# A change to a kernel

A Trainium2 kernel in Tile for eight cores. Each change is traced through the code before it is run; then its result is given, and at the end why.

## The inputs

From the reference program:

~~~python
kernel_name = 'mk_sandwich_d1_jaxref_r8_477394'
~~~

The reference program's inputs, by name, type and shape, before any split over the cores:

~~~text
L0_attn_x: bfloat16 [1, 2048, 256]
L0_attn_w_qkv: bfloat16 [256, 768]
L0_attn_w_o: bfloat16 [256, 256]
L0_ffn_ln_w: bfloat16 [256]
L0_ffn_ff_ln_w: bfloat16 [256]
L0_ffn_wq: bfloat16 [256, 2048]
L0_ffn_wk: bfloat16 [256, 512]
L0_ffn_wv: bfloat16 [256, 512]
L0_ffn_wo: bfloat16 [2048, 256]
L0_ffn_gate_w: bfloat16 [256, 8]
L0_ffn_w1: bfloat16 [8, 256, 896]
L0_ffn_w3: bfloat16 [8, 256, 896]
L0_ffn_w2: bfloat16 [8, 896, 256]
~~~

## The kernel

This version passes the check below. Parts that the changes do not touch are left out, as marked.

~~~python
import numpy as np
from contextlib import ExitStack
import concourse.bass as bass
import concourse.tile as tile
from concourse import mybir, masks
FP = mybir.dt.float32
BF = mybir.dt.bfloat16
HF = mybir.dt.float16
I32 = mybir.dt.int32
AF = mybir.ActivationFunctionType
OP = mybir.AluOpType
AX = mybir.AxisListType
GROUPS = [list(range(8))]
L1_SHIFT = -2.0
L1_MEAN, L1_HI = 2.0 ** -12, 1e9
L2_SHIFT = (-20.0, -65.0, -80.0)
L2_LO, L2_HI = 1e-30, 1e35
EPS = 1e-5
# ... lines 19 to 24 stand in the diff
    pos = (8 * np.arange(256)[None, :] + np.arange(8)[:, None]).astype(np.float32)
    inv1 = (1.0 / 10000.0 ** (np.arange(0, 16, 2, dtype=np.float32) / 16)).astype(np.float32)
    f1 = inv1[(np.arange(128) % 16) % 8]
    a1 = (pos[:, None, :] * f1[None, :, None]).astype(np.float32)
    t1 = np.stack([np.cos(a1), np.sin(a1)], axis=2)
    inv2 = (1000000.0 ** (-np.arange(0, 128, 2, dtype=np.float32) / 128)).astype(np.float32)
    f2 = inv2[np.arange(128) % 64]
    a2 = (pos[:, None, :] * f2[None, :, None]).astype(np.float32)
    sg = np.where(np.arange(128) < 64, 1.0, -1.0).astype(np.float32)[None, :, None]
    t2 = np.stack([np.cos(a2), np.sin(a2) * sg], axis=2)
    r = np.arange(128) // 16
    ik = np.arange(128) % 16
    m = np.zeros((8, 128, 4, 16), np.float32)
    for c in range(8):
        iq = np.arange(16)[None, :]
        ok = (ik[:, None] < iq) | ((ik[:, None] == iq) & (r[:, None] <= c))
        m[c] = np.where(ok, 0.0, -60000.0)[:, None, :]
    hm = (np.arange(128)[:, None] // 16 == np.arange(8)[None, :]).astype(np.float32)
    kg = (128 * np.arange(4)[:, None, None] + np.arange(8)[None, :, None] + 8 * np.arange(16)[None, None, :]).reshape(-1)
    kg = np.broadcast_to(kg, (128, 512))
# ... lines 45 to 56 stand in the diff
    hmd = nc.inline_tensor(hm, name="hm_tab")
    kgd = nc.inline_tensor(kg, name="key_tab")
    qgd = nc.inline_tensor(qg, name="query_tab")
    with ExitStack() as st:
        const = st.enter_context(tc.tile_pool(name="const", bufs=1))
        work = st.enter_context(tc.tile_pool(name="work", bufs=2))
        wpool = st.enter_context(tc.tile_pool(name="wts", bufs=NR))
        dram = st.enter_context(tc.tile_pool(name="dram", bufs=1, space=bass.MemoryType.DRAM))
        psA = st.enter_context(tc.tile_pool(name="psA", bufs=1, space=bass.MemoryType.PSUM))
        six = {}
        def banks(*pools):
            if "st" in six:
                six["st"].close()
            six["st"] = ExitStack()
            six["n"] = six.get("n", 0) + 1
            for (k, n) in pools:
                six[k] = six["st"].enter_context(tc.tile_pool(name=f"ps{k}{six['n']}", bufs=n,
# ... lines 74 to 80 stand in the diff
        def pS(shape, dt=FP, name="s"):
            return six["S"].tile(shape, dt, name=name, tag="S")
        def pG(shape, dt=FP, name="g"):
            return six["G"].tile(shape, dt, name=name, tag="G")
        def pY(shape, dt=FP, name="y"):
            return psA.tile(shape, dt, name=name, tag="y")
        K1r = [kt_([128, 8, 256], HF, f"K1r{t}") for t in range(2)]
        K2r = [kt_([128, 8, 512], HF, f"K2r{t}") for t in range(2)]
        V1h = [kt_([128, 8, 272], HF, f"V1h{t}") for t in range(2)]
        V2h = [kt_([128, 8, 512], HF, f"V2h{t}") for t in range(2)]
        oall = [dram.tile([128, 8, 256], BF, name="oall0"), kt_([128, 8, 256], BF, "oall1")]
        fgr = const.tile([128, 8, 2], HF, name="fgr")
        opened = ExitStack()
        cc = opened.enter_context(tc.collective(
            replica_groups=GROUPS, sems=13,
            shared_outs=[x[:] for x in K1r + K2r + V1h + V2h + oall + [fgr]]))
# ... lines 97 to 104 left out
        xo = kt_([128, 2, 256], BF, "xo")
        xv = ins["L0_attn_x"][0, :, :].rearrange("(t p c) d -> p t (c d)", p=128, c=8)
        nc.sync.dma_start(out=xo[:], in_=xv[:, :, bass.ds(pid * 256, 256)])
        wqkv = kt_([128, 2, 768], BF, "wqkv")
        nc.scalar.dma_start(out=wqkv[:], in_=ins["L0_attn_w_qkv"][:, :].rearrange("(k p) n -> p k n", p=128))
        rt1 = kt_([128, 2, 256], FP, "rt1")
        nc.sync.dma_start(out=rt1[:], in_=t1d[bass.ds(pid, 1), :, :].rearrange("o p (a i) -> p (o a) i", a=2))
        hmt = kt_([128, 8], FP, "hmt")
        nc.scalar.dma_start(out=hmt[:], in_=hmd[:, :])
        parity = kt_([128, 2], FP, "parity")
        nc.vector.tensor_reduce(out=parity[:], in_=hmt[:].rearrange("p (j two) -> p two j", two=2), axis=AX.X, op=OP.add)
        qx = [kt_([128, 2, 8, 128], HF, f"qx{t}") for t in range(2)]
        mask = kt_([128, 4, 16], HF, "mask")
        nc.sync.dma_start(out=mask[:], in_=mkd[bass.ds(pid, 1), :, :, :].rearrange("o p a i -> p (o a) i"))
        qgt = kt_([128, 8], FP, "qgt")
        nc.sync.dma_start(out=qgt[:], in_=qgd[bass.ds(pid, 1), :, :].rearrange("o p a -> p (o a)"))
        ident = kt_([128, 128], HF, "ident")
        masks.make_identity(nc, ident[:])
        identf = kt_([128, 128], FP, "identf")
        masks.make_identity(nc, identf[:])
        ones = kt_([128, 1], BF, "ones")
        nc.vector.memset(ones[:], 1.0)
# ... lines 127 to 136 left out
        def rsqrt_act(var_ap, nm):
# ... lines 138 to 140 left out
            nc.vector.reciprocal(r[:], t[:])
# ... lines 142 to 148 left out
        def transpose2(src, dst, pool, scale=None):
# ... lines 150 to 186 left out
        def proj1(t, col0, dst, behind=None, tag=None):
            if tag is None:
                pp = [p([128, 2, 128], FP, "pp") for p in (pS, pG)]
            else:
                pt = psA.tile([128, 2, 2, 128], FP, name="pp", tag=tag)
                pp = [pt[:, i, :, :] for i in range(2)]
# ... lines 193 to 199 left out
            ts = slice(t * 128, (t + 1) * 128)
# ... lines 201 to 206 left out
        qT1 = [kt_([128, 2, 128], HF, f"qT1{t}") for t in range(2)]
# ... lines 208 to 217 left out
        kT1, vaugs = [], []
        VPAT = "R (k i) f -> S (R i) k f"
        K1h = []
        def load_k1(t):
            K1 = kt_([128, 2, 8, 8, 16], HF, f"K1h{t}")
            K1h.append(K1)
            arrive(t, K1r[t][:])
            for m in range(2):
                c = nc.vector.tensor_copy(K1[:, m, :, :, :].rearrange("p k r i -> p r k i"),
                                          K1r[t][:, :, m * 128:(m + 1) * 128].rearrange("p r (k i) -> p r k i", i=16))
            return c
        for t in range(2):
            vaug = kt_([128, 16, 17], HF, f"vaug{t}")
            nc.vector.memset(vaug[:, :, 16:17], 1.0)
            kT = kt_([128, 256], HF, f"kT1{t}")
            kT1.append(kT)
            c = proj1(t, 256, kT[:].rearrange("p (m i) -> p m i", m=2), hold[0] if t else None, "y" if t else None)
            bcast(t, K1r[t][:], kT[:], "R p f -> S p R f")
            pv = pS([128, 256], FP, "pv")
            for k in range(2):
                nc.tensor.matmul(pv[:], lhsT=xnT[t][:, k, :], rhs=wqkv[:, k, 512:768], start=(k == 0), stop=(k == 1))
            nc.scalar.copy(vaug[:, :, 0:16], pv[:].rearrange("p (h d) -> p h d", d=16))
            vaugs.append(vaug)
            bcast(2 + t, V1h[t][:], vaug[:].rearrange("p h c -> p (h c)"), VPAT)
            if t == 0:
                proj1(t, 0, qT1[t][:], c)
                q0 = expand_q(0)
                with tc.issue_after(q0.ins):
                    hold = [load_k1(0)]
        wu = pG([128, 512], FP, "wu")
        for i in range(5):
            nc.tensor.matmul(wu[:], lhsT=xnT[1][:, 0, :], rhs=wrot[:, 0, :], start=True, stop=True)
        proj1(1, 0, qT1[1][:], c, "acc")
        expand_q(1)
        arrive(2, V1h[0][:])
        load_k1(1)
        arrive(3, V1h[1][:])
        thr = kt_([128, 2], FP, "thr")
        nc.gpsimd.tensor_scalar(thr[:], qgt[:].rearrange("p (t c) -> p t c", c=4)[:, :, 0], 1.0, L1_MEAN, OP.add, OP.mult)
        def wload(d, i):
            tc.add_manual_dep(nc.sync.dma_start(out=d, in_=i).ins, hold[0].ins.name,
                              mybir.DependencyInfo(mybir.DependencyClass.Sync, mybir.DependencyReason.DATA),
                              reason="behind an exchange of keys")
        wo1 = kt_([128, 2, 256], BF, "wo1")
        wload(wo1[:], ins["L0_attn_w_o"][:, :].rearrange("(k p) n -> p k n", p=128))
        rt2 = kt_([128, 2, 256], HF, "rt2")
        wload(rt2[:], t2d[bass.ds(pid, 1), :, :].rearrange("o p (a i) -> p (o a) i", a=2))
        lnw = kt_([128, 2], BF, "lnw")
        ffw = kt_([128, 2], BF, "ffw")
        with nc.allow_non_contiguous_dma(reason="tiny"):
            wload(lnw[:], ins["L0_ffn_ln_w"][:].rearrange("(k p) -> p k", p=128))
            wload(ffw[:], ins["L0_ffn_ff_ln_w"][:].rearrange("(k p) -> p k", p=128))
        wk2 = kt_([128, 2, 512], BF, "wk2")
        wq2 = kt_([128, 2, 2048], BF, "wq2")
        def load_qk2(dst, key, c):
            sg_ = work.tile([128, 2, 512], BF, name="wstage")
            wload(sg_[:], ins[key][:, c * 512:(c + 1) * 512].rearrange("(k p) n -> p k n", p=128))
# ... lines 275 to 279 left out
        load_qk2(wq2, "L0_ffn_wq", 0)
        wv2 = kt_([128, 2, 512], BF, "wv2")
        wload(wv2[:], ins["L0_ffn_wv"][:, :].rearrange("(k p) n -> p k n", p=128))
        gw = kt_([128, 2, 8], BF, "gw")
        wload(gw[:], ins["L0_ffn_gate_w"][:, :].rearrange("(k p) n -> p k n", p=128))
        lnf = kt_([128, 2], FP, "lnf")
        nc.vector.tensor_scalar(lnf[:], lnw[:], (1.0 + EPS) ** -0.5, None, OP.mult)
        fff = kt_([128, 2], FP, "fff")
# ... lines 288 to 299 stand in the diff
            W[e] = (ab[:, 0, :, :], ab[:, 1, :, :], c)
        Ss, Ps = {}, {}
        def steps(n, qk, ex, av, ahead=3, lag=1):
            for i in range(min(ahead, n)):
                q = qk(i)
                if i == 0:
                    yield q
            for i in range(n):
# ... lines 308 to 312 left out
                yield q
            for i in range(max(0, n - lag), n):
                av(i)
        def some(g, n):
            for _ in range(n):
                q = next(g)
            return q
        def rest(g):
            for _ in g:
                pass
# ... lines 323 to 345 left out
        def att1(t):
            O = []
            chunks = [(kt, m) for kt in range(8 * (t + 1)) for m in range(2)]
            last = 8 * (t + 1) - 1
            def qk(n):
                kt, m = chunks[n]
                q0 = q_lo(t, kt)
                S = pS([128, 8, 128], FP, "S1")
                diag = kt >= 8 * t
                for h0 in (0, 4):
                    q = nc.tensor.matmul(S[:, h0:h0 + 4, q0:128],
                                         lhsT=K1h[kt // 8][:, m, kt % 8, :, :].rearrange("p r i -> p (r i)"),
                                         rhs=qx[t][:, m, h0:h0 + 4, q0:128], start=True, stop=not diag,
                                         skip_group_check=True)
                    if diag:
                        nc.tensor.matmul(S[:, h0:h0 + 4, q0:q0 + 16], lhsT=ident[:], rhs=mask[:], start=False, stop=True,
# ... lines 362 to 370 left out
            def av(n):
                kt, m = chunks[n]
                P = Ps.pop((t, n))
                if n == 0:
                    O.append(psA.tile([128, 16, 17], FP, name="o1", tag="acc"))
# ... lines 376 to 380 left out
        kgt = kt_([128, 512], HF, "kgt")
        def safe_rows(lhsT, kchunk, scale, qg4, av, l_out):
            def scores(c):
                S = pS([128, 512], FP, "Sx")
                nc.tensor.matmul(S[:], lhsT=lhsT, rhs=kchunk(c), start=True, stop=True)
                sm = work.tile([128, 512], FP, name="sm", tag="wstage")
                nc.vector.tensor_scalar(sm[:], kgt[:], qg4[:, c:c + 1], -1e30, OP.is_gt, OP.mult)
                nc.vector.tensor_tensor(sm[:], sm[:], S[:], OP.add)
                return sm
            mx = work.tile([128, 4], FP, name="mx")
            for c in range(4):
                nc.vector.reduce_max(out=mx[:, c:c + 1], in_=scores(c)[:], axis=AX.X)
            nm = work.tile([128, 1], FP, name="nm")
            nc.vector.reduce_max(out=nm[:], in_=mx[:], axis=AX.X)
            nc.vector.tensor_scalar(nm[:], nm[:], -scale, None, OP.mult)
            l4 = work.tile([128, 4], FP, name="l4")
            for c in range(4):
                P = Pring[2 * c][:].rearrange("p h q -> p (h q)")
                nc.scalar.activation(P, scores(c)[:], AF.Exp, scale=scale, bias=nm[:], accum_out=l4[:, c:c + 1])
                pt = pS([128, 4, 128], HF, "ptx")
                for kt in range(4):
                    nc.tensor.transpose(pt[:, kt, :], P[:, kt * 128:(kt + 1) * 128], ident[:])
                PT = Pring[2 * c + 1][:]
                nc.vector.tensor_copy(PT, pt[:])
                for kt in range(4):
                    av(c * 4 + kt, PT[:, kt, :])
            nc.vector.reduce_sum(out=l_out, in_=l4[:], axis=AX.X)
# ... lines 408 to 414 left out
        xp = kt_([128, 2, 256], FP, "xp")
# ... lines 416 to 419 left out
        K2h = [None, None]
        QT = [None, None]
# ... lines 422 to 431 left out
        def rope4(dst, w, h0, hT, t, on_act, pool):
# ... lines 433 to 443 left out
            ts = slice(t * 128, (t + 1) * 128)
# ... lines 445 to 449 left out
        def chain(t, O, on_act, pool, safe=None):
            if safe is not None:
                at = safe
            else:
                l = O[:, :, 16]
                rl = work.tile([128, 16], FP, name="rl1")
                nc.vector.reciprocal(rl[:], l)
                at = work.tile([128, 256], HF, name="at")
# ... lines 458 to 482 left out
            last = rope4(kT2[:], wk2, 0, hT, t, on_act, pool)
# ... lines 484 to 500 left out
        def rope_q(t, g, on_act, pool):
            return rope4(QT[t][:, 4 * g:4 * g + 4, :], wq2, 4 * g, hTs[t], t, on_act, pool)
# ... lines 503 to 513 left out
        scale2 = 1.0 / float(np.sqrt(128.0))
        held = []
        def wo_add(t, g, OT, rl, leave=False):
            for j in range(2):
                pw = (pS if t else pG)([128, 2, 256], FP, "pw")
                for h in range(2):
                    nc.tensor.matmul(pw[:, h, :], lhsT=OT[:, 2 * j + h, :], rhs=wo2[:, 4 * g + 2 * j + h, :],
                                     start=True, stop=True)
                for h in range(2):
                    def add(j=j, h=h, pw=pw):
                        nc.vector.scalar_tensor_tensor(xp[:, t, :], pw[:, h, :], rl[:, 2 * j + h:2 * j + h + 1],
                                                       xp[:, t, :], OP.mult, OP.add)
                    if leave and j:
                        held.append((0, add))
                    else:
                        add()
        def att2(t):
# ... lines 531 to 534 left out
            def qk(n):
                g, kt = divmod(n, nk)
                q0 = q_lo(t, kt)
                S = pS([128, 4, 128], FP, "S2")
# ... lines 539 to 548 left out
            def ex(n):
# ... lines 550 to 552 left out
                S = Ss.pop(n)
                cuts = [(0, 16, 0), (16, 128, 1)] if t == 0 and kt == 0 else [(q0, 128, t + 1)]
                for (a0, a1, i) in cuts:
                    nc.scalar.activation(P[:, :, a0:a1], S[:, :, a0:a1], AF.Exp, scale=scale2, bias=L2_SHIFT[i])
                Ps[n] = P
                if t == 0:
                    a = acc.setdefault(g, [])
                    if g in (0, 3) or kt < 3:
                        a.append(P)
                    elif kt == 3:
                        p2, a[2] = a[2], work.tile([128, 4, 128], BF, name="aP")
                        nc.gpsimd.memset(a[2][:, :, 0:32], 0.0)
                        nc.gpsimd.tensor_copy(a[2][:, :, 32:48], p2[:, :, 32:48])
                        nc.gpsimd.tensor_tensor(a[2][:, :, 48:128], p2[:, :, 48:128], P[:, :, 48:128], OP.add)
                    else:
                        nc.gpsimd.tensor_tensor(a[2][:, :, q0:128], a[2][:, :, q0:128], P[:, :, q0:128], OP.add)
                    return
                if kt == 0:
                    acc[g] = [work.tile([128, 4, 128], BF, name="aL", tag="wstage"), None, P]
                a = acc[g]
                if kt == 1:
                    nc.vector.tensor_tensor(a[0][:, :, q0:128], a[2][:, :, q0:128], P[:, :, q0:128], OP.add)
                    if q0:
                        nc.vector.tensor_copy(a[0][:, :, 0:q0], a[2][:, :, 0:q0])
                elif kt in pool_kt:
                    if kt == pool_kt[0]:
                        a[2] = P
                    elif kt == pool_kt[1]:
                        a[1] = work.tile([128, 4, 128], BF, name="aP")
# ... lines 582 to 585 left out
                        nc.gpsimd.tensor_tensor(a[1][:, :, q0:128], a[2][:, :, q0:128], P[:, :, q0:128], OP.add)
                    else:
                        nc.gpsimd.tensor_tensor(a[1][:, :, q0:128], a[1][:, :, q0:128], P[:, :, q0:128], OP.add)
                elif kt > 1:
                    nc.vector.tensor_tensor(a[0][:, :, q0:128], a[0][:, :, q0:128], P[:, :, q0:128], OP.add)
            def av(n):
                g, kt = divmod(n, nk)
                q0 = q_lo(t, kt)
                if kt == 0:
                    O2[g] = psA.tile([128, 4, 128], FP, name="o2", tag=("y", "acc")[g % 2])
                P = Ps.pop(n)
                nc.tensor.matmul(O2[g][:, :, q0:128], lhsT=V2h[kt // 8][:, kt % 8, g * 128:(g + 1) * 128],
# ... lines 598 to 600 left out
                elif n == 4 * nk - 1:
                    finish(g)
            def finish(g):
                OT = work.tile([128, 4, 128], BF, name="OT")
                nc.scalar.copy(OT[:], O2[g][:])
                pl = pS([128, 4], FP, "pl")[:]
                for h in range(4):
                    parts = acc[g] if t == 0 else acc[g][:2]
                    for (i, a) in enumerate(parts):
                        nc.tensor.matmul(pl[:, h:h + 1], lhsT=a[:, h, :], rhs=ones[:], start=(i == 0),
                                         stop=(i == len(parts) - 1))
                rl = work.tile([128, 4], FP, name="rl2")
                nc.vector.reciprocal(rl[:], pl)
                ge = work.tile([128, 4], FP, name="ge")
                nc.vector.tensor_scalar(ge[:], pl, L2_LO, None, OP.is_ge)
                nc.vector.scalar_tensor_tensor(okl[:, t, 4 * g:4 * g + 4], pl, L2_HI, ge[:], OP.is_le, OP.mult)
                wo_add(t, g, OT, rl, t == 1 and g == 3)
            return steps(4 * nk, qk, ex, av)
# ... lines 619 to 624 stand in the diff
            ms = work.tile([128, 1], FP, name="ms2")
            nc.vector.scalar_tensor_tensor(ms[:], mve[:, 0:1], mve[:, 0:1], mve[:, 1:2], OP.mult, OP.add)
            r, pw = rsqrt(ms[:], "e", EPS, True)
# ... lines 628 to 633 stand in the diff
            htf = work.tile([128, 2, 128], FP, name="htf", bufs=1)
            for k in range(2):
                nc.scalar.activation(htb[:, k, t, :], p[:, k, :], AF.Copy, scale=fff[:, k:k + 1])
                nc.vector.tensor_scalar(htf[:, k, :], p[:, k, :], fff[:, k:k + 1], None, OP.mult)
            yield
            pg = pool([128, 8], FP, "pg")
            for k in range(2):
                nc.tensor.matmul(pg[:], lhsT=htf[:, k, :], rhs=gwf[:, k, :], start=(k == 0), stop=(k == 1))
            lg = work.tile([128, 8], FP, name="lg")
            nc.vector.tensor_copy(lg[:], pg[:])
            top = work.tile([128, 8], FP, name="top")
            nc.vector.max(out=top[:], in_=lg[:])
            th = work.tile([128, 1], FP, name="th")
            nc.vector.tensor_tensor(th[:], top[:, 0:1], top[:, 1:2], OP.subtract)
            nc.scalar.activation(th[:], th[:], AF.Tanh, scale=0.5)
            g2 = work.tile([128, 1], FP, name="g2")
            nc.vector.tensor_scalar(g2[:], th[:], -0.5, 0.5, OP.mult, OP.add)
            s1 = work.tile([128, 8], FP, name="s1")
            nc.vector.tensor_scalar(s1[:], lg[:], top[:, 0:1], th[:], OP.is_ge, OP.mult)
            s2 = work.tile([128, 8], FP, name="s2")
# ... lines 654 to 659 stand in the diff
        def moe_steps(items, pool, ahead, silu, nxt, left=None):
            fch = [(e, ts, f0, min(2 // len(ts), 7 - f0)) for (e, ts) in items for f0 in range(0, 7, 2 // len(ts))]
            Y = {}
            late0 = []
            if left is None:
                held[:], late0 = [], held[:]
            late = [(LATE0 + i, add) for (i, (_, add)) in enumerate(late0)]
            def gu(n):
                e, ts, f0, nf = fch[n]
                p = pool([128, 2, 256], FP, "gu")
                w = 128 * len(ts)
                for a in range(2):
                    for f in range(nf):
# ... lines 673 to 679 stand in the diff
            def act(n):
                e, ts, f0, nf = fch[n]
                p = Ss.pop(n)
                w = 128 * len(ts) * nf
                sg = work.tile([128, 256], BF, name="sg" if silu else "sgt", bufs=3 if silu else 2)
                if silu:
                    nc.scalar.activation(sg[:, 0:w], p[:, 0, 0:w], AF.Silu)
                else:
                    th = work.tile([128, 256], FP, name="tg", tag="rp", bufs=2)
                    nc.scalar.activation(th[:, 0:w], p[:, 0, 0:w], AF.Tanh, scale=0.5)
                    nc.vector.scalar_tensor_tensor(sg[:, 0:w], th[:, 0:w], 1.0, p[:, 0, 0:w], OP.add, OP.mult)
                ac = work.tile([128, 256], BF, name="ac", bufs=3)
                c = nc.vector.tensor_tensor(ac[:, 0:w], p[:, 1, 0:w], sg[:, 0:w], OP.mult)
                Ps[n] = ac
                if late and n >= late[0][0]:
                    with ExitStack() as es:
                        if late0:
                            late0.pop()
                            es.enter_context(tc.issue_after(c.ins))
                        late.pop(0)[1]()
            def down(n):
                e, ts, f0, nf = fch[n]
                ac = Ps.pop(n)
                for (i, t) in enumerate(ts):
                    if f0 == 0:
                        Y[e, t] = psA.tile([128, 256], FP, name="ye", tag=("y", "acc")[(i + turn[0]) % 2])
                    for f in range(nf):
# ... lines 707 to 713 stand in the diff
                                                           xp[:, t, :], OP.mult, OP.add)
                        late.append((n + 4, add))
                if f0 + nf == 7:
                    nxt(e)
            yield from steps(len(fch), gu, act, down, ahead=ahead)
            if left is None:
                for (_, add) in late:
                    add()
            else:
                left += late
        ob = kt_([128, 2, 256], BF, "ob")
        def final_ln(t):
            mvf = work.tile([128, 2], FP, name="mvf")
            bn(xp[:, t, :], mvf[:])
            r = rsqrt_act(mvf[:, 1:2], "f") if t else rsqrt(mvf[:, 1:2], "f")
            yf = work.tile([128, 256], FP, name="yf", tag="rp")
            nc.vector.tensor_scalar(yf[:], xp[:, t, :], mvf[:, 0:1], None, OP.subtract)
            nc.vector.scalar_tensor_tensor(ob[:, t, :], yf[:], r[:], x1[:, t, :], OP.mult, OP.add)
        ch = chain(0, O1[0], False, pY)
        next(ch)
        for c in range(1, 4):
            with tc.issue_after(hold[1].ins):
                load_qk2(wq2, "L0_ffn_wq", c)
        with tc.issue_after(some(a1, 7).ins):
            next(ch)
        with tc.issue_after(some(a1, 1).ins):
            rest(ch)
        for g in range(4):
            rope_q(0, g, False, pY)
        some(a1, 22)
# ... lines 744 to 746 left out
        next(a2)
        rest(a1)
        banks(("S", 4), ("G", 2))
        ch = chain(1, O1b[0], True, pG)
        next(ch)
        with tc.issue_after(some(a2, 14).ins):
            next(ch)
        with tc.issue_after(some(a2, 2).ins):
            rest(ch)
        load_kv2(1)
        for e in range(NR):
            load_expert(e)
        rope_q(1, 0, True, pG)
        rest(a2)
        ro = route(0, pG)
        with tc.issue_after(next(ro).ins):
            order_k2(1, range(2, 4), nc.gpsimd)
        a2 = att2(1)
        some(a2, 7)
        with tc.issue_after(hold[0].ins):
            q1 = rope_q(1, 1, True, pG)
        with tc.issue_after(some(a2, 11).ins), tc.issue_after(q1.ins):
            next(ro)
        with tc.issue_after(some(a2, 4).ins):
            rest(ro)
        some(a2, 3)
        rope_q(1, 2, True, pG)
        some(a2, 16)
        rope_q(1, 3, True, pG)
        rest(a2)
# ... lines 777 to 784 stand in the diff
        ro = route(1, pG)
        next(ro)
        with tc.issue_after(some(mo, 4 - LATE0).ins):
            next(ro)
# ... lines 789 to 818 stand in the diff
                              in_=oall[1][p0:p1])
        opened.close()
        def gather(dst, src, pattern="R p f -> S p R f"):
            with tc.collective(replica_groups=GROUPS, sems=1, shared_outs=[dst]) as c:
                n = c.remote_dma_broadcast_einops(dst, src, remote_sem=c.sems[0], repeat=pattern,
                                                   sizes={"k": 8} if "k" in pattern else None)
                c.wait_inc(c.sems[0], n, acquire=[dst])
        kall = dram.tile([128, 8, 512], HF, name="kall")
        kall1 = dram.tile([128, 8, 256], HF, name="kall1")
        def safe_kv2(t, kT2, v2):
            gather(kall[:], kT2[:].rearrange("p g i -> p (g i)"))
            gather(V2h[t][:], v2[:], VPAT)
            K2 = kt_([128, 4, 8, 8, 16], HF, f"K2h{t}")
            for g in range(4):
                for kt in range(8):
# ... lines 834 to 903 stand in the diff
~~~

## The check

Each version is built for the chip and then run in the instruction-level simulator with its race detector on. The run must end, and the outputs must be finite and agree with the reference within bounds. A version can fail by a data race, a semaphore race, a deadlock, NaN or inf, wrong values, a read of memory that it has not written, or a refusal by the build. The simulator fills memory that was never written with NaN and refuses most reads of bytes that still belong to an earlier tile. Tile gives a tile its slot at its first write; tiles of one tag take their slots in the order in which the code first writes them, while other ready work may be reordered; a deadlock over slots is found when the kernel is built. The race detector takes semaphore waits and drains, with what follows from them, as order. Queue order serves between TensorE's matmuls and transposes, except in the row-tile case below; on another engine it does not order a compute instruction's write after an earlier compute instruction's read, whatever the distance. It also counts as data races, when nothing orders them, two engines on one PSUM bank and 32-partition quadrant, reads included; two matmuls from different row tiles of one tiling mode into one bank and quadrant; and two Pool instructions in which different Q7 cores both read or both write the same 16 partitions, the cores being counted from each operand's start partition. A wait on an engine's compute instruction covers its earlier compute instructions. Most reads of SBUF or PSUM bytes last written under another tensor's name are refused, padding included.

## Change 1, to the kernel above

~~~diff
--- before.py
+++ after.py
@@ -19,6 +19,7 @@
 LATE0 = 0
 PIECES = ((9, 0, 32), (11, 32, 80), (12, 80, 128))
 NR = 4
+SP, CAP = 4, 128
 def input_shard_spec():
     return {}
 def _tables():
@@ -45,12 +46,15 @@
     qg = (8 * (np.arange(128)[None, :, None, None] + 128 * np.arange(2)[None, None, :, None])
           + np.arange(8)[:, None, None, None] - 512 * np.arange(4)[None, None, None, :]).reshape(8, 128, 8)
     c_ = np.ascontiguousarray
-    return (c_(t1.reshape(8, 128, 512).astype(np.float32)), c_(t2.reshape(8, 128, 512).astype(np.float16)),
+    tri = np.stack([np.triu(np.ones((128, 128)), 1), np.ones((128, 128)),
+                    np.broadcast_to(np.arange(128) - 1000.0, (128, 128))], axis=1)
+    return (c_(tri.astype(np.float16)), c_(t1.reshape(8, 128, 512).astype(np.float32)), c_(t2.reshape(8, 128, 512).astype(np.float16)),
             c_(m.astype(np.float16)), c_(hm), c_(kg.astype(np.float16)), c_(qg.astype(np.float32)))
 def kernel(tc, ins, outs):
     nc = tc.nc
     out = outs[0]
-    t1, t2, mk, hm, kg, qg = _tables()
+    tri_, t1, t2, mk, hm, kg, qg = _tables()
+    trid = nc.inline_tensor(tri_, name="place_tab")
     t1d = nc.inline_tensor(t1, name="rope1_tab")
     t2d = nc.inline_tensor(t2, name="rope2_tab")
     mkd = nc.inline_tensor(mk, name="mask_tab")
@@ -74,7 +78,7 @@
                                                               space=bass.MemoryType.PSUM))
         banks(("S", 4), ("G", 2))
         st.callback(lambda: six["st"].close())
-        TAG = dict(K1r0="kr", K1r1="kr1", wo2="kr", K1h0="kh0", K2h1="kh0",
+        TAG = dict(w13x="K2r1", w2x="K2r0", perm="P4", yes="P4", sps="qx1", permw="P5", permT="P6", hg="P7", K1r0="kr", K1r1="kr1", wo2="kr", K1h0="kh0", K2h1="kh0",
                    kgt="kr1", kT21="kT20", v21="v20", qx0="qx0", qx1="qx1", QT1="qx0", wqkv="QT0", wrot="wv2", rt1="wk2")
         def kt_(shape, dt, name):
             return const.tile(shape, dt, name=name, tag=TAG.get(name, name))
@@ -288,12 +292,18 @@
         nc.vector.tensor_copy(fff[:], ffw[:])
         gwf = kt_([128, 2, 8], FP, "gwf")
         nc.vector.tensor_copy(gwf[:], gw[:])
+        tri = kt_([128, 3, 128], HF, "tri")
+        wload(tri[:], trid[:, :, :])
         wo2 = kt_([128, 16, 256], BF, "wo2")
         wload(wo2[:], ins["L0_ffn_wo"][:, :].rearrange("(k p) n -> p k n", p=128))
         W = {}
-        def load_expert(e):
-            ab = wpool.tile([128, 2, 2, 896], BF, name="w13")
-            c = wpool.tile([128, 7, 256], BF, name="w2")
+        def load_expert(e, extra=False):
+            if extra:
+                ab = kt_([128, 2, 2, 896], BF, "w13x")
+                c = kt_([128, 7, 256], BF, "w2x")
+            else:
+                ab = wpool.tile([128, 2, 2, 896], BF, name="w13")
+                c = wpool.tile([128, 7, 256], BF, name="w2")
             wload(ab[:, 0, :, :], ins["L0_ffn_w1"][e, :, :].rearrange("(k p) n -> p k n", p=128))
             wload(ab[:, 1, :, :], ins["L0_ffn_w3"][e, :, :].rearrange("(k p) n -> p k n", p=128))
             wload(c[:], ins["L0_ffn_w2"][e, :, :].rearrange("(k p) n -> p k n", p=128))
@@ -619,6 +629,7 @@
         htb = kt_([128, 2, 2, 128], BF, "htb")
         we = kt_([128, 2, 8], FP, "we")
         weh = kt_([128, 2, 8], FP, "weh")
+        hnb = kt_([128, 2, 256], HF, "hnb")
         def route(t, pool):
             mve = work.tile([128, 2], FP, name="mve")
             bn(xp[:, t, :], mve[:])
@@ -628,6 +639,7 @@
             yield pw
             hn = work.tile([128, 256], FP, name="hn", bufs=1)
             nc.vector.tensor_scalar(hn[:], xp[:, t, :], r[:], None, OP.mult)
+            nc.gpsimd.tensor_copy(hnb[:, t, :], hn[:])
             p = pool([128, 2, 128], FP, "tpf")
             for k in range(2):
                 nc.tensor.transpose(p[:, k, :], hn[:, k * 128:(k + 1) * 128], identf[:])
@@ -654,6 +666,53 @@
             nc.vector.tensor_scalar(s2[:], lg[:], top[:, 1:2], g2[:], OP.is_ge, OP.mult)
             nc.vector.tensor_tensor(we[:, t, :], s1[:], s2[:], OP.add)
             nc.vector.tensor_scalar(weh[:, t, :], we[:, t, :], 0.5, None, OP.mult)
+        sparse = {}
+        def place(pool, fg):
+            n = 8 - SP
+            m = work.tile([128, 2, n], HF, name="mh")
+            nc.vector.tensor_scalar(m[:], we[:, :, SP:], 0.0, None, OP.is_gt)
+            pp = pool([128, 3, n], FP, "pos")
+            for (i, a, t, first, last) in ((0, 0, 0, True, True), (1, 1, 0, True, False), (1, 0, 1, False, True),
+                                           (2, 1, 0, True, False), (2, 1, 1, False, True)):
+                q = nc.tensor.matmul(pp[:, i, :], lhsT=tri[:, a, :], rhs=m[:, t, :], start=first, stop=last)
+            ps = work.tile([128, 2, n], FP, name="place")
+            nc.vector.scalar_tensor_tensor(ps[:], m[:], -1000.0, pp[:, 0:2, :], OP.mult, OP.add)
+            perm = kt_([128, 2, n, 128], HF, "perm")
+            pw = kt_([128, 2, n, 128], HF, "permw")
+            for t in range(2):
+                for e in range(n):
+                    nc.vector.tensor_scalar(perm[:, t, e, :], tri[:, 2, :], ps[:, t, e:e + 1], None, OP.is_equal)
+            mx = work.tile([128, 1], FP, name="mx")
+            nc.vector.tensor_reduce(out=mx[:], in_=pp[:, 2, :], axis=AX.X, op=OP.max)
+            nc.vector.tensor_scalar(fg, mx[:], CAP + 0.5, None, OP.is_le)
+            yield q
+            hg = kt_([128, 2, n, 128], BF, "hg")
+            for k in range(2):
+                ph = pool([128, n * 128], FP, "hgp")
+                for t in range(2):
+                    nc.tensor.matmul(ph[:], lhsT=hnb[:, t, k * 128:(k + 1) * 128],
+                                     rhs=perm[:, t, :, :].rearrange("p e s -> p (e s)"), start=(t == 0), stop=(t == 1))
+                nc.scalar.activation(hg[:, k, :, :].rearrange("p e s -> p (e s)"), ph[:], AF.Copy, scale=fff[:, k:k + 1])
+            for t in range(2):
+                for e in range(n):
+                    nc.gpsimd.tensor_scalar(pw[:, t, e, :], perm[:, t, e, :], we[:, t, SP + e:SP + e + 1], None, OP.mult)
+            sparse["hg"] = hg
+            sparse["y"] = kt_([128, n, 256], BF, "yes")
+            yield
+            pT = kt_([128, 2, n, 128], BF, "permT")
+            for t in range(2):
+                pt = pool([128, n, 128], HF, "pTp")
+                for e in range(n):
+                    nc.tensor.transpose(pt[:, e, :], pw[:, t, e, :], ident[:])
+                nc.scalar.copy(pT[:, t, :, :], pt[:])
+            sparse["pT"] = pT
+        def spread(t, pool):
+            a = pool([128, 256], FP, "sum")
+            for e in range(8 - SP):
+                nc.tensor.matmul(a[:], lhsT=sparse["pT"][:, t, e, :], rhs=sparse["y"][:, e, :], start=(e == 0),
+                                 stop=(e == 7 - SP))
+            nc.scalar.copy(sps[:, t, :], a[:])
+            nc.vector.tensor_tensor(xp[:, t, :], a[:], xp[:, t, :], OP.add)
         turn = [0]
         def moe(*a):
             rest(moe_steps(*a))
@@ -673,7 +732,8 @@
                         for k in range(2):
                             q = nc.tensor.matmul(p[:, a, f * w:(f + 1) * w],
                                              lhsT=W[e][a][:, k, (f0 + f) * 128:(f0 + f + 1) * 128],
-                                             rhs=htb[:, k, ts[0]:ts[-1] + 1, :].rearrange("p t q -> p (t q)"),
+                                             rhs=sparse["hg"][:, k, e - SP, :] if ts[0] == 2 else
+                                             htb[:, k, ts[0]:ts[-1] + 1, :].rearrange("p t q -> p (t q)"),
                                              start=(k == 0), stop=(k == 1))
                 Ss[n] = p
                 return q
@@ -707,7 +767,10 @@
                         c = (f * len(ts) + i) * 128
                         nc.tensor.matmul(Y[e, t][:], lhsT=ac[:, c:c + 128], rhs=W[e][2][:, f0 + f, :],
                                          start=(f0 + f == 0), stop=(f0 + f == 6))
-                    if f0 + nf == 7:
+                    if f0 + nf == 7 and t == 2:
+                        turn[0] += 1
+                        nc.scalar.copy(sparse["y"][:, e - SP, :], Y[e, t][:])
+                    elif f0 + nf == 7:
                         turn[0] += 1
                         def add(e=e, t=t):
                             nc.vector.scalar_tensor_tensor(xp[:, t, :], Y[e, t][:], (we if silu else weh)[:, t, e:e + 1],
@@ -777,8 +840,12 @@
         def load_next(e):
             if e + NR < 8:
                 load_expert(e + NR)
+        def load_on(e):
+            if e < 3:
+                load_expert(e + 5)
         def keep(e):
             pass
+        load_expert(4, True)
         moe([(0, (0,))], pG, 2, False, keep, held)
         mo = moe_steps([(e, (0,)) for e in range(1, 4)], pS, 3, True, keep)
         some(mo, 1 + LATE0 + 3)
@@ -789,30 +856,43 @@
         with tc.issue_after(some(mo, 2).ins):
             rest(ro)
         rest(mo)
+        fg = kt_([128, 2], HF, "fg")
+        sps = kt_([128, 2, 256], FP, "sps")
+        mo = moe_steps([(0, (1,)), (1, (1,)), (2, (1,)), (4, (2,)), (5, (2,)), (6, (2,)), (7, (2,)), (3, (1,))], pS, 3, True,
+                       load_on)
+        pl = place(pG, fg[:, 1:2])
+        with tc.issue_after(some(mo, 2).ins):
+            next(pl)
+        with tc.issue_after(some(mo, 5).ins):
+            next(pl)
         okm = work.tile([128, 1], FP, name="okm")
         nc.vector.tensor_reduce(out=okm[:], in_=okl[:].rearrange("p t h -> p (t h)"), axis=AX.X, op=OP.min)
-        fg = kt_([128, 2], HF, "fg")
-        nc.vector.tensor_copy(fg[:], okm[:].to_broadcast([128, 2]))
+        nc.vector.tensor_copy(fg[:, 0:1], okm[:])
         bcast(10, fgr[:], fg[:], "R p f -> S p R f")
-        moe([(e, (1,)) for e in range(4)], pS, 3, True, load_next)
-        moe([(e, (0, 1)) for e in range(4, 5)] + [(e, (0,)) for e in range(5, 8)], pS, 3, True, keep)
+        some(mo, 9)
+        rest(pl)
+        some(mo, 15)
+        spread(0, pG)
         final_ln(0)
         bcast(8, oall[0][:], ob[:, 0, :], "R p f -> S p R f")
+        spread(1, pG)
         def store(t, eng):
             eng.dma_start(out=out[0, t * 1024:(t + 1) * 1024, :].rearrange("(p c) d -> p c d", c=8), in_=oall[t][:])
         arrive(8, oall[0][:])
         store(0, nc.sync)
-        moe([(e, (1,)) for e in range(5, 8)], pS, 3, True, keep)
+        rest(mo)
         final_ln(1)
         for (i, p0, p1) in PIECES:
             bcast(i, oall[1][p0:p1], ob[p0:p1, 1, :], "R p f -> S p R f")
         arrive(10, fgr[:])
-        okb = work.tile([128, 1], BF, name="okb")
-        nc.vector.tensor_reduce(out=okb[:], in_=fgr[:].rearrange("p r f -> p (r f)"), axis=AX.X, op=OP.min)
-        pk = pG([1, 1], FP, "pk")
-        nc.tensor.matmul(pk[:], lhsT=okb[:], rhs=ones[:], start=True, stop=True)
+        okb = work.tile([128, 2], BF, name="okb")
+        nc.vector.tensor_reduce(out=okb[:], in_=fgr[:].rearrange("p r f -> p f r"), axis=AX.X, op=OP.min)
+        pk = pG([1, 2], FP, "pk")
+        nc.tensor.matmul(pk[:], lhsT=ones[:], rhs=okb[:], start=True, stop=True)
+        ok2 = kt_([1, 2], FP, "ok2")
+        nc.vector.tensor_scalar(ok2[:], pk[:], 127.5, None, OP.is_ge)
         ok = kt_([1, 1], I32, "ok")
-        nc.vector.tensor_scalar(ok[:], pk[:], 127.5, None, OP.is_ge)
+        nc.vector.scalar_tensor_tensor(ok[:], ok2[:, 0:1], 2.0, ok2[:, 1:2], OP.mult, OP.add)
         for (i, p0, p1) in PIECES:
             arrive(i, oall[1][p0:p1])
             nc.sync.dma_start(out=out[0, 1024 + 8 * p0:1024 + 8 * p1, :].rearrange("(p c) d -> p c d", c=8),
@@ -834,70 +914,79 @@
                     c0 = g * 128 + kt * 16
                     nc.sync.dma_start(out=K2[:, g, kt, :, :], in_=kall[:, :, c0:c0 + 16])
             K2h[t] = K2
-        okv = nc.values_load(ok[0:1, 0:1], min_val=0, max_val=1)
-        with tc.If(okv < 1):
-            nc.sync.dma_start(out=kgt[:], in_=kgd[:, :])
-            K1h = []
-            for t in range(2):
-                gather(kall1[:], kT1[t][:])
-                gather(V1h[t][:], vaugs[t][:].rearrange("p h c -> p (h c)"), VPAT)
-                K1 = kt_([128, 2, 8, 8, 16], HF, f"K1h{t}")
-                for m in range(2):
-                    for kt in range(8):
-                        c0 = m * 128 + kt * 16
-                        nc.sync.dma_start(out=K1[:, m, kt, :, :], in_=kall1[:, :, c0:c0 + 16])
-                K1h.append(K1)
-            ats = []
-            for t in range(2):
-                q = const.tile([128, 2, 8, 128], HF, name="qxs", tag="qx0")
-                for m in range(2):
-                    for h in range(8):
-                        nc.vector.tensor_scalar(q[:, m, h, :], qT1[t][:, m, :], hmt[:, h:h + 1], None, OP.mult)
-                at = work.tile([128, 256], HF, name="at")
-                with tc.For_i(0, 2) as m, tc.For_i(0, 8) as h8:
-                    v1x = work.tile([128, 16, 16], HF, name="v1x", bufs=1)
-                    k1x = const.tile([128, 2048], HF, name="k1x", tag="QT0")
-                    for hf in range(2):
-                        nc.vector.tensor_copy(v1x[:, hf * 8:(hf + 1) * 8, :],
-                                              V1h[hf][:, :, bass.ds(h8 * 17 + m * 136, 16)])
-                        nc.vector.tensor_copy(k1x[:, hf * 1024:(hf + 1) * 1024],
-                                              K1h[hf][:].rearrange("p m k r i -> p (m k r i)")[:, bass.ds(m * 1024, 1024)])
-                    ob_ = psA.tile([128, 16], FP, name="osx", tag="y")
-                    q1 = work.tile([128, 128], HF, name="q1x", bufs=1)
-                    nc.vector.tensor_copy(q1[:], q[:].rearrange("p m h q -> p (m h q)")[:, bass.ds(m * 1024 + h8 * 128, 128)])
-                    def avx(kt, PT, ob_=ob_):
-                        nc.tensor.matmul(ob_[:], lhsT=PT, rhs=v1x[:, kt, :], start=(kt == 0), stop=(kt == 15))
-                    lx = work.tile([128, 1], FP, name="lx")
-                    safe_rows(q1[:], lambda c: k1x[:, c * 512:(c + 1) * 512], 0.25, qgt[:, 4 * t:4 * t + 4], avx, lx[:])
-                    nc.vector.reciprocal(lx[:], lx[:])
-                    nc.vector.tensor_scalar(at[:, bass.ds(m * 128 + h8 * 16, 16)], ob_[:], lx[:], None, OP.mult)
-                ats.append(at)
-            for t in range(2):
-                rest(chain(t, None, False, pG, ats[t]))
-                for g in range(4):
-                    rope_q(t, g, False, pG)
-            for t in range(2):
-                for g in range(4):
-                    lx = work.tile([128, 4], FP, name="lx2")
-                    OT = work.tile([128, 4, 128], BF, name="OT")
-                    for j in range(4):
-                        ob_ = psA.tile([128, 128], FP, name="osx", tag="y")
-                        def avx(kt, PT, ob_=ob_, g=g):
-                            nc.tensor.matmul(ob_[:], lhsT=V2h[kt // 8][:, kt % 8, g * 128:(g + 1) * 128], rhs=PT,
-                                             start=(kt == 0), stop=(kt == 15))
-                        def kch(c, g=g):
-                            return K2h[c // 2][:, g, :, :, :].rearrange("p k r i -> p (k r i)")[
-                                :, (c % 2) * 512:(c % 2 + 1) * 512]
-                        safe_rows(QT[t][:, 4 * g + j, :], kch, scale2, qgt[:, 4 * t:4 * t + 4], avx, lx[:, j:j + 1])
-                        nc.vector.tensor_copy(OT[:, j, :], ob_[:])
-                    rl = work.tile([128, 4], FP, name="rl2")
-                    nc.vector.reciprocal(rl[:], lx[:])
-                    wo_add(t, g, OT, rl)
-                rest(route(t, pS))
-            for e in range(NR):
-                load_expert(e)
-            moe([(e, (0, 1)) for e in range(8)], pS, 3, True, load_next)
-            for t in range(2):
-                final_ln(t)
-                gather(oall[t][:], ob[:, t, :])
-                store(t, nc.sync)
+        okv = nc.values_load(ok[0:1, 0:1], min_val=0, max_val=3)
+        with tc.If(okv < 3):
+            with tc.If(okv > 1):
+                for t in range(2):
+                    nc.vector.tensor_tensor(xp[:, t, :], xp[:, t, :], sps[:, t, :], OP.subtract)
+                moe([(e, (0, 1)) for e in range(SP, 8)], pS, 3, True, keep)
+                for t in range(2):
+                    final_ln(t)
+                    gather(oall[t][:], ob[:, t, :])
+                    store(t, nc.sync)
+            with tc.If(okv < 2):
+                nc.sync.dma_start(out=kgt[:], in_=kgd[:, :])
+                K1h = []
+                for t in range(2):
+                    gather(kall1[:], kT1[t][:])
+                    gather(V1h[t][:], vaugs[t][:].rearrange("p h c -> p (h c)"), VPAT)
+                    K1 = kt_([128, 2, 8, 8, 16], HF, f"K1h{t}")
+                    for m in range(2):
+                        for kt in range(8):
+                            c0 = m * 128 + kt * 16
+                            nc.sync.dma_start(out=K1[:, m, kt, :, :], in_=kall1[:, :, c0:c0 + 16])
+                    K1h.append(K1)
+                ats = []
+                for t in range(2):
+                    q = const.tile([128, 2, 8, 128], HF, name="qxs", tag="qx0")
+                    for m in range(2):
+                        for h in range(8):
+                            nc.vector.tensor_scalar(q[:, m, h, :], qT1[t][:, m, :], hmt[:, h:h + 1], None, OP.mult)
+                    at = work.tile([128, 256], HF, name="at")
+                    with tc.For_i(0, 2) as m, tc.For_i(0, 8) as h8:
+                        v1x = work.tile([128, 16, 16], HF, name="v1x", bufs=1)
+                        k1x = const.tile([128, 2048], HF, name="k1x", tag="QT0")
+                        for hf in range(2):
+                            nc.vector.tensor_copy(v1x[:, hf * 8:(hf + 1) * 8, :],
+                                                  V1h[hf][:, :, bass.ds(h8 * 17 + m * 136, 16)])
+                            nc.vector.tensor_copy(k1x[:, hf * 1024:(hf + 1) * 1024],
+                                                  K1h[hf][:].rearrange("p m k r i -> p (m k r i)")[:, bass.ds(m * 1024, 1024)])
+                        ob_ = psA.tile([128, 16], FP, name="osx", tag="y")
+                        q1 = work.tile([128, 128], HF, name="q1x", bufs=1)
+                        nc.vector.tensor_copy(q1[:], q[:].rearrange("p m h q -> p (m h q)")[:, bass.ds(m * 1024 + h8 * 128, 128)])
+                        def avx(kt, PT, ob_=ob_):
+                            nc.tensor.matmul(ob_[:], lhsT=PT, rhs=v1x[:, kt, :], start=(kt == 0), stop=(kt == 15))
+                        lx = work.tile([128, 1], FP, name="lx")
+                        safe_rows(q1[:], lambda c: k1x[:, c * 512:(c + 1) * 512], 0.25, qgt[:, 4 * t:4 * t + 4], avx, lx[:])
+                        nc.vector.reciprocal(lx[:], lx[:])
+                        nc.vector.tensor_scalar(at[:, bass.ds(m * 128 + h8 * 16, 16)], ob_[:], lx[:], None, OP.mult)
+                    ats.append(at)
+                for t in range(2):
+                    rest(chain(t, None, False, pG, ats[t]))
+                    for g in range(4):
+                        rope_q(t, g, False, pG)
+                for t in range(2):
+                    for g in range(4):
+                        lx = work.tile([128, 4], FP, name="lx2")
+                        OT = work.tile([128, 4, 128], BF, name="OT")
+                        for j in range(4):
+                            ob_ = psA.tile([128, 128], FP, name="osx", tag="y")
+                            def avx(kt, PT, ob_=ob_, g=g):
+                                nc.tensor.matmul(ob_[:], lhsT=V2h[kt // 8][:, kt % 8, g * 128:(g + 1) * 128], rhs=PT,
+                                                 start=(kt == 0), stop=(kt == 15))
+                            def kch(c, g=g):
+                                return K2h[c // 2][:, g, :, :, :].rearrange("p k r i -> p (k r i)")[
+                                    :, (c % 2) * 512:(c % 2 + 1) * 512]
+                            safe_rows(QT[t][:, 4 * g + j, :], kch, scale2, qgt[:, 4 * t:4 * t + 4], avx, lx[:, j:j + 1])
+                            nc.vector.tensor_copy(OT[:, j, :], ob_[:])
+                        rl = work.tile([128, 4], FP, name="rl2")
+                        nc.vector.reciprocal(rl[:], lx[:])
+                        wo_add(t, g, OT, rl)
+                    rest(route(t, pS))
+                for e in range(NR):
+                    load_expert(e)
+                moe([(e, (0, 1)) for e in range(8)], pS, 3, True, load_next)
+                for t in range(2):
+                    final_ln(t)
+                    gather(oall[t][:], ob[:, t, :])
+                    store(t, nc.sync)
~~~

### Trace

1. The hunks in order.
 - `SP, CAP = 4, 128`.
 - `_tables` gains `tri`, fp16 `[128, 3, 128]`, returned first; the kernel unpacks it into `tri_`, from which `trid` is made.
 - `TAG`: `w13x` on K2r1, `w2x` on K2r0, `perm` and `yes` on P4, `permw` P5, `permT` P6, `hg` P7, `sps` qx1.
 - A load of `tri`; `load_expert` gets an `extra` path.
 - `hnb`, fp16 `[128, 2, 256]`, is written by Pool in `route`.
 - New `place` and `spread`; PSUM tiles from the pool passed in (pG).
 - `gu` takes `hg` when `ts[0] == 2`; `down` then copies Y into `yes`.
 - The schedule: `load_on`, the eight-item `mo`, two `next(pl)`, a two-column flag, `ok` in 0..3.
 - The tail: an outer `If`, with one `If` for dense experts and one for the full fallback.

2. Tables. `np.stack(..., axis=1)` of three `[128, 128]` arrays gives `[128, 3, 128]`, and `tri` has that shape. Row 2 holds -1000 to -873; every integer there is exact in fp16. The return order matches `tri_, t1, t2, mk, hm, kg, qg`. Closed.

3. `w13x` is 2·2·896·2 = 7168 bytes in K2r1's 8·512·2 = 8192; `w2x` is 7·256·2 = 3584 in K2r0's 8192. Can a peer still be writing K2r1? `order_k2(1, range(2, 4), nc.gpsimd)` precedes `a2 = att2(1)`, while `load_expert(4, True)` follows `rest(a2)`. The bodies with the waits for K2r are left out; K2h could not be built without arrival. Could the open collective keep the slot? `wo2` already shares tag kr with `K1r0`, also in `shared_outs`, and is loaded and used before `opened.close()`. The fallback's gathers go to `kall`, `kall1`, `V1h`, `V2h` and `oall`, never K2r. No later read of the old tiles appears.

4. Weight slots. wpool has four, holding experts 0 to 3. `load_on(0)`, `(1)`, `(2)` load 5, 6, 7 after the t=1 pass of 0, 1, 2; their t=0 pass ended with the earlier `rest(mo)`. Expert 3 stays to the last item. `W[4]` is the extra pair. No slot is needed while its reader lies later in the order.

5. `place`, counts. `m` comes from `we[:, :, SP:]`, `[128, 2, 4]`; `rest(ro)` for t=1 has written `we`. The `pos` tile has three column groups in one bank. Group 0 is one matmul; group 1 is a start and then an accumulate, adjacent; likewise group 2. The Trainium skill (PSUM) says a start clears the written-bits of the bank, not its data, so finished groups survive, and no start falls between a pair. `triu(..., 1)` as lhsT gives the number of earlier partitions chosen; group 1 adds all of tile 0. Correct exclusive positions.

6. `place`, matching. `ps` = pos - 1000 where chosen, otherwise pos ≥ 0, which never meets -1000..-873. The operation has one PSUM input, `pp`, and one SBUF input, `m`. Positions 128 and up match nothing, and then `mx` ≥ 129 > 128.5 clears the flag. The `fg[:, 1:2]` write happens in the first `next(pl)`, column 0 comes from `okm`, and both stand before `bcast(10, ...)`. No unwritten flag bytes.

7. `hg`. lhsT `hnb[:, t, 128 features]` and rhs `perm` `[128, 512]` are fp16; the output is 512 fp32, exactly 2 KiB, one bank. `hnb` is filled for t=0 by `route(0)` and for t=1 by `route(1)`, both finished. It holds `hn` before `fff`, and the activation's `scale=fff` supplies that factor, as for `htb`. Pool's `pw` reads only SBUF, with every operand at partition 0, so each Q7 core keeps to its own 16 partitions. fp16 transposes go to an fp16 PSUM tile with an fp16 identity. Legal.

8. Is `sparse["hg"]` set before Python reaches it? Each item has four chunks (f0 = 0, 2, 4, 6; widths 2, 2, 2, 1). Items 0, 1, 2 take n = 0..11 and expert 4 starts at n = 12. In `steps` the first `next` issues qk(0), the k-th reaches i = k - 2; lines 308 to 312 are left out, but `ahead=3` can put qk no further than i + 3. After 2 + 5 nexts qk is at 8, and the second `next(pl)` sets `hg` and `y`. qk(12) comes with the eleventh. Closed.

9. `yes` against `perm` on P4: the readers of `perm` are the `hgp` matmuls and the `pw` products, all in the second `next(pl)`. The first write of `yes` is the copy at down(15), with i = 16, the eighteenth next. `some(mo, 9)` makes 16, so it comes in the following `some(mo, 15)`. The slot frees without a cycle.

10. Is `yes` complete at `spread(0, pG)`? Nexts total 2 + 5 + 9 + 15 = 31, so i = 29, and with `lag=1` down has reached 28. Expert 7 covers n = 24..27, so its copy is issued with one chunk to spare. `rest(pl)` stands before and sets `pT`. 33 yields exist, so none runs dry.

11. Y banks. `turn[0]` rises once per single-tile item. Item 2 ends at down(11), its `add` due at act(15); expert 4 takes the other tag, and expert 5 needs item 2's at down(16), after the add. Expert 4's copy is at down(15). The tags alternate without a cycle.

12. `spread`: lhsT `pT` is slot × token, rhs `yes` slot × 256, giving token × 256 weighted by `we`. ScalarE and VectorE both read bank `a`; Tile orders two engines on one bank within a tensor, as for `p` in `route`. `sps` needs 2048 bytes of qx1's 4096, and `qx[1]` has no printed read after `rest(a1)`; the fallback recreates only `qx0`. `spread(1, pG)` adds to `xp[:, 1, :]` before expert 3's late add; the sum is the same, and Tile keeps the updates ordered.

13. `final_ln(0)`: tile 0 has experts 0 to 3 from the earlier `moe` and `rest(mo)`, and 4 to 7 from `spread(0)`. `final_ln(1)` follows the last `rest(mo)`, whose end issues the late adds. Values complete.

14. Flag. `okb` is the minimum over ranks, `[128, 2]`; `ones` as lhsT `[128, 1]` gives `[1, 2]`; 128 ≥ 127.5. `ok` = 2·attention + capacity. 3 skips everything, 2 takes away `sps` and runs experts 4 to 7 densely with W[4..7] and `htb`, 0 or 1 recomputes all. All ranks read the same flags, so branches with gathers are taken together.

15. Does the fallback still need P4 to P7? `safe_rows` writes and reads `Pring[2 * c]` and `Pring[2 * c + 1]`, indices 0 to 7, after `perm` and the rest. If these entries of `Pring`, 0 to 7, were tiles on those tags written before `perm`, the slot could not free and the build would find a deadlock. The definition of `Pring` is left out. What is printed: `safe_rows` transposes P with an fp16 `ident` into an fp16 tile, and a transpose writes its input dtype, so `Pring` is fp16; `ex` of att2 admits sums up to `L2_HI` = 1e35, beyond fp16, so its P is of another dtype. Like `kgt`, tiles first written in the fallback get their slot only there, after `yes`, `permw`, `permT` and `hg`. This stays the least certain place; no printed line shows a cycle.

16. Space: `tri` 768 bytes, `hnb` 1024, small work tiles, and at most some growth of P slots; the total cannot be formed.

17. Weighing. No printed access lacks a writer, an order or a legal operand. The riskiest new access is `spread(0)` reading `yes`, closed by `some(mo, 15)` reaching down(28). The doubt left is step 15. The forecast is that the version passes.

Verdict before the run: it passes the check (chance of passing: 71 in 100).

### Result

The version deadlocked.

~~~text
concourse.bass_interp.DeadlockException: Deadlock detected!
Tile w13_7415 (needed by I-3483, BassTileConditionalBlock from kernel.py::927) is waiting for a slot of tag 'w13' (without tag= or offset=, a tile's tag is its name) of pool 'wts' (bufs=4); only 3 of that tag's slots are held (by w13_2636, w13_2720, w13_2782), but this control-flow block can't start until as many are free as its body uses.
If the tiles on a line above must be live at the same time, raise bufs= for their tag or give some of them another tag.
Core 0 deadlocked waiting for tile slot w13_7415 (space=SB, bytes=917504, tag=Some("w13_wts_101")) in instruction I-3483
~~~

## Trying a fix

The message stops at the block of kernel.py::927, which by the hunk header is `with tc.If(okv < 2):`. Its `load_expert(e)` calls need all four `w13` slots of `wts`. Three are held by `w13_2636`, `w13_2720` and `w13_2782`, likely experts 5, 6 and 7, which `load_on` loads. The changed tail reads these in `moe([(e, (0, 1)) for e in range(SP, 8)], ...)`, inside the same `with tc.If(okv < 3):`. Tiles first written outside that block are likely released only after it, yet the inner block waits for them within it. Nesting both arms set this off. The fix tried here lets the second arm start after the outer block ends. More buffers would only cost space. `w2` has the same pattern and cure; `w13x` and `w2x` are not rewritten there.

~~~diff
--- before.py
+++ after.py
@@ -925,5 +925,5 @@
                     gather(oall[t][:], ob[:, t, :])
                     store(t, nc.sync)
-            with tc.If(okv < 2):
+        with tc.If(okv < 2):
                 nc.sync.dma_start(out=kgt[:], in_=kgd[:, :])
                 K1h = []
~~~

The first block now only reads experts 4 to 7 and takes no `w13` or `w2` slot. When it ends, the three slots can be released before the second block asks for four. Values 0 to 3 still select the same arms, because 2 meets only the first and 0 or 1 only the second. No space is added. The simulator has not yet judged the new tags, placement and `spread`, so a hidden race or wrong value remains the main risk. Chance of passing: 69 in 100.

The patched version passed the check.

The pass confirms that taking the fallback block out of `with tc.If(okv < 3):` removes the slot cycle. It does not show which arms ran, and the patched version was not run on a chip. The patch cures the fault and keeps all of the change except the single outer test. "0 or 1 only the second" is true of the arms alone: both values also enter the first block, then fail `okv > 1`.

## Why change 1 failed

The deciding rule is the message's own, here for a block that first writes all its `w13` tiles itself: it starts only when as many slots are free as its body uses, all four. A tile's release depends on all its accessors, and an `If` is scheduled as one unit, so a reader inside the outer block puts the release after it. The pass agrees with this, since the patch only moves the fallback block out. Before the change, experts 4 to 7 had their last readers before the single `If`, and its identical `load_expert` loop found the slots free.

On a chip. The build stops while the instructions are being ordered, so no program exists and nothing reaches a chip.

The trace in hindsight. Step 4 went wrong: "No slot is needed while its reader lies later in the order." It followed only `load_on` and the main pass. Step 14 did note that flag 2 runs "experts 4 to 7 densely with W[4..7]", but did not ask where those tiles were loaded, or what `load_expert(e)` in the next arm then needs. The arms were treated as alternatives; for slots, both lay inside one outer `If`, and the patched version separates them.

Step 15 asked the right kind of question, whether the fallback can get its slots, but only of the `P4` to `P7` tags. Step 17's doubt therefore pointed at the wrong tiles.

To carry over. When a new conditional arm reads tiles that were loaded before the block enclosing it, count those tiles as held for the whole enclosing block. Then check that any block inside it loading under the same tag still finds as many free slots as its body uses.
